# A change to a kernel

A Trainium2 kernel in raw Bass. Each change is traced through the code before it is run; then its result is given, and at the end why.

## The inputs

From the reference program:

~~~python
kernel_name = 'mk_adj_resnorm_d2_adj_r2_4a912c'
~~~

The reference program's inputs, by name, type and shape:

~~~text
x: float32 [5120, 64]
adj: float32 [5120, 5120]
L0_gnn_W_u: float32 [64, 64]
L0_gnn_diag_u: float32 [2048]
L0_gnn_par_u: float32 [2]
L0_gnn_W_i: float32 [64, 64]
L0_gnn_diag_i: float32 [3072]
L0_gnn_par_i: float32 [2]
L0_gnn_ln_gamma: float32 [64]
L0_gnn_ln_beta: float32 [64]
L1_gnn_t: float32 [1]
L1_gnn_B: float32 [64, 64]
L1_gnn_W1: float32 [65, 128]
L1_gnn_b1: float32 [128]
L1_gnn_W2: float32 [128, 64]
L1_gnn_b2: float32 [64]
~~~

## The kernel

This version passes the check below.

~~~python
from contextlib import ExitStack
import concourse.bass as bass
from concourse import mybir
F32 = mybir.dt.float32
F32R = mybir.dt.float32r
ALU = mybir.AluOpType
ACT = mybir.ActivationFunctionType
AX = mybir.AxisListType
P = 128
D = 64
N = 5120
T = N // P
H = 128
USERS = 2048
LN_EPS = 1e-5
W = 512
NB = N // W
CH = W // P
G = 4
NG = T // G
RAW = NG // 2
HN = G * P // 2
WC = W // 2
TURN_AT = {0: 2, 5: 7, 9: 9}
VGROUPS = sorted(TURN_AT)
PGROUPS = [g for g in range(NG) if g not in TURN_AT]
NV, NP = len(VGROUPS), len(PGROUPS)
HALVES = 2
RQ = HALVES * NV
QC = W // 4
RB1 = G * P // HALVES // 32
H_FREE = 2
X_PARTS = [G, 3 * G, 6 * G, T]
ROUNDS = NG + 4
BLK = 32
Q = P // BLK
ROWS2 = 256
RB = ROWS2 // BLK
NG2 = N // ROWS2
PIECES = 2
QW = N // PIECES // Q
SETS = N // P
SETS_P = SETS // PIECES
SLOTS = 4
TJ = 10
TPP = SETS_P // TJ
TBUF = 3
ZB = 8
G2 = ROWS2 // P
OC = D + 1
BANK_YT = 0
BANK_T = 2
BANK_Y = BANK_T + 3
BANK_P2 = 6
BANK_XST, BANK_E = 6, 7
BANK_H = 2
BANK_X1T, BANK_HID, BANK_Z, BANK_U = 4, 5, 0, 1
BANK_ZM = 2
BANK_ACC = 6
BANK_OUT = 1
def build(nc, x, adj, W_u, diag_u, par_u, W_i, diag_i, par_i, ln_gamma, ln_beta, t, B, W1, b1, W2, b2, out):
    ctx = ExitStack()
    with ctx:
        def sb(name, shape, dt=F32, scope=ctx):
            return scope.enter_context(nc.sbuf_tensor(name, shape, dt))
        def sem(name):
            return ctx.enter_context(nc.semaphore(name))
        ps = ctx.enter_context(nc.psum_tensor("ps", [P, 8, 512], F32))
        ident = sb("ident", [P, P])
        X = sb("X", [P, T, D])
        hT = sb("hT", [P, N])
        diag = sb("diag", [P, T])
        wu = sb("wu", [D, D])
        wi = sb("wi", [D, D])
        pars = sb("pars", [P, 4])
        pp = sb("pp", [P, 2])
        gam = sb("gam", [P, D])
        bet = sb("bet", [P, D])
        b2r = sb("b2r", [P, D])
        diag_rows = sb("diag_rows", [T, P])
        Bs = sb("Bs", [D, D])
        BTs = sb("BTs", [D, D])
        w1 = sb("w1", [D, H])
        w1t = sb("w1t", [P, 1])
        b1c = sb("b1c", [P, 1])
        tc = sb("tc", [P, 1])
        hbias = sb("hbias", [P, 1])
        w2 = sb("w2", [H, D])
        minus_half = sb("minus_half", [P, G])
        add_halves = sb("add_halves", [P, D])
        centre = sb("centre", [P, 2, D])
        BTc = sb("BTc", [D, D])
        w2c = sb("w2c", [H, D])
        b2c = sb("b2c", [P, D])
        csum = sb("csum", [P, 3])
        out_sel = sb("out_sel", [P, OC])
        y = sb("y", [P, 2, CH, D])
        hid = sb("hid", [P, G * P])
        accT = sb("accT", [P, 2, ROWS2])
        with ExitStack() as first:
            raw = sb("raw", [P, RAW, G, W], scope=first)
            rawq = sb("rawq", [P, RQ, RB1, QC], scope=first)
            AT = sb("AT", [P, NP, CH, G * P], scope=first)
            VT = sb("VT", [P, NV, CH, G * P], scope=first)
            E = sb("E", [P, T, D], scope=first)
            yT = sb("yT", [P, 2, W], scope=first)
        xs = hT[:, 0:2 * G * D].rearrange("p (s t d) -> p s t d", s=2, d=D)
        xsT = hT[0:D, 2 * G * D:2 * G * D + G * P]
        SCRATCH = 2 * G * D + G * P
        with ExitStack() as second:
            Z = sb("Z", [P, T, D], scope=second)
            Zm = sb("Zm", [P, SETS, D], scope=second)
            xS = sb("xS", [D, SETS, Q, BLK], scope=second)
            raw2 = sb("raw2", [P, SLOTS, RB, QW], scope=second)
            tt = sb("tt", [P, TBUF, TJ, ROWS2], scope=second)
            a = sb("a", [P, 2, G, D], scope=second)
            sq = sb("sq", [P, 2, G, D + 1], scope=second)
            sums = sb("sums", [P, G], scope=second)
            sqsum = sb("sqsum", [P, 2, G], scope=second)
            rstd = sb("rstd", [P, 2, G], scope=second)
            x1 = sb("x1", [P, 2, G, D], scope=second)
            ot = sb("ot", [P, G2, OC], scope=second)
            oz = sb("oz", [P, G2, D], scope=second)
            o = sb("o", [P, G2, D], scope=second)
            osq = sb("osq", [P, G2, D], scope=second)
            ovar = sb("ovar", [P, 3, G2], scope=second)
            eps_t = sb("eps_t", [P, G2], scope=second)
        R = X
        xT = hT[0:D, :]
        e_consts_in, consts_in = sem("e_consts_in"), sem("consts_in")
        x_in = [sem(f"x_in{i}") for i in range(len(X_PARTS))]
        diag_turned, diag_made, B_turned, BT_made = sem("diag_turned"), sem("diag_made"), sem("B_turned"), sem("BT_made")
        raw_in = [sem(f"raw_in{s}") for s in range(RAW)]
        id_zero, id_made = sem("id_zero"), sem("id_made")
        pp_made, hb_made = sem("pp_made"), sem("hb_made")
        xs_made, xs_turned, xsT_copied, e_mm, e_made = (sem(n) for n in ("xs_made", "xs_turned", "xsT_copied", "e_mm", "e_made"))
        x_doubled, base_made = sem("x_doubled"), sem("base_made")
        hT_zeroed = sem("hT_zeroed")
        t_done, at_ready = sem("t_done"), sem("at_ready")
        rawq_in = [sem(f"rawq_in{c}") for c in range(RQ)]
        vt_made = sem("vt_made")
        p1_done, yT_copied, y_turned = sem("p1_done"), sem("yT_copied"), sem("y_turned")
        y_ready = sem("y_ready")
        p2_done, h_added = sem("p2_done"), sem("h_added")
        add_made, centre_made, eps_set = sem("add_made"), sem("centre_made"), sem("eps_set")
        h_centred, sq1_made, sq1_summed, rstd1_ready, h_scaled = (
            sem(n) for n in ("h_centred", "sq1_made", "sq1_summed", "rstd1_ready", "h_scaled"))
        sq2_made, sq2_summed, rstd2_ready = sem("sq2_made"), sem("sq2_summed"), sem("rstd2_ready")
        a_ready, a_summed, a_centred, x1_ready = (sem(n) for n in ("a_ready", "a_summed", "a_centred", "x1_ready"))
        half_made, orstd_ready = sem("half_made"), sem("orstd_ready")
        x1_turned, xT_copied, z_mm, hid_mm, hid_made, u_mm = (
            sem(n) for n in ("x1_turned", "xT_copied", "z_mm", "hid_mm", "hid_made", "u_mm"))
        x1b_made, z_copied, r_ready = (sem(n) for n in ("x1b_made", "z_copied", "r_ready"))
        csums_made, cent_made, sel_made, ones_set = sem("csums_made"), sem("cent_made"), sem("sel_made"), sem("ones_set")
        xS_copied = sem("xS_copied")
        zm_mm, zm_copied = sem("zm_mm"), sem("zm_copied")
        raw2_sp = [sem(f"raw2_sp{c}") for c in range(SLOTS)]
        raw2_act = [sem(f"raw2_act{c}") for c in range(SLOTS)]
        tt_made, tt_read = sem("tt_made"), sem("tt_read")
        acc_copied, o_turned, ot_made = sem("acc_copied"), sem("o_turned"), sem("ot_made")
        oz_made, o_part, o_made, o_squared = sem("oz_made"), sem("o_part"), sem("o_made"), sem("o_squared")
        ovar_made, orstd_made, out_made = sem("ovar_made"), sem("orstd_made"), sem("out_made")
        stored = sem("stored")
        adj_cols = adj.rearrange("(g r p) c -> p g r c", r=G, p=P)
        out_v = out.rearrange("(t p) d -> p t d", p=P)
        adj_v = adj.rearrange("(m b r) c -> r m b c", b=RB1, r=BLK)
        x_v = x.rearrange("(t p) d -> p t d", p=P)
        UT = USERS // P
        E_CONSTS, CONSTS = 7, 8
        RSTD_SCALE = float(D) ** 0.5
        def quarter(n, q):
            m, c = n // PIECES, n % PIECES
            rows = adj[m * ROWS2:(m + 1) * ROWS2, (c * Q + q) * QW:(c * Q + q + 1) * QW]
            return rows.rearrange("(b r) c -> r b c", r=BLK)
        def load_quarter(eng, n, q, landed):
            eng.dma_start(raw2[q * BLK:(q + 1) * BLK, n % SLOTS, :, :], quarter(n, q)).then_inc(landed, 16)
        def load_vgroup(eng, J, first_col, v, quarters, landed):
            for h in range(HALVES):
                u = HALVES * v + h
                slot = u % RQ
                if not (isinstance(J, int) and HALVES * NV * J + u < RQ):
                    eng.wait_ge(vt_made, HALVES * NV * J + u - RQ + 1)
                for q in quarters:
                    src = adj_v[:, VGROUPS[v] * HALVES + h, :, bass.ds(first_col + q * QC, QC)]
                    eng.dma_start(rawq[q * BLK:(q + 1) * BLK, slot, :, :], src).then_inc(landed[slot], 16)
        def vgroup_in(eng, J, u, landed):
            eng.wait_ge(landed[u % RQ], 16 * Q * (HALVES * NV // RQ * J + u // RQ + 1))
        def wait_slot(eng, n):
            if n >= SLOTS:
                eng.wait_ge(tt_made, TPP * (n - SLOTS + 1))
            else:
                if n == 0:
                    eng.wait_ge(vt_made, HALVES * NV * NB)
                eng.wait_ge(p2_done, 2 * (NG * (NB - 1) + (0, 4, 7, 10)[n]))
        def set_runs(g):
            runs, b = [], 0
            while b < G * Q:
                c, rest = divmod(g * G * Q + b, Q * SETS_P)
                q, j = divmod(rest, SETS_P)
                end = min(G * Q, b + SETS_P - j)
                runs.append((b, end, c * SETS_P + j, q))
                b = end
            return runs
        RUNS = [len(set_runs(g)) for g in range(NG)]
        def acc(m):
            return ps[:, BANK_ACC + m % 2, 0:ROWS2]
        block = ctx.enter_context(nc.Block())
        @block.sync
        def _(sp):
            def load_x(i):
                tiles = slice(X_PARTS[i - 1] if i else 0, X_PARTS[i])
                sp.dma_start(X[:, tiles, :], x_v[:, tiles, :]).then_inc(x_in[i], 16)
            def load_consts():
                with nc.allow_non_contiguous_dma("small constants, once"):
                    for dst, src in (
                        (gam[:, :], ln_gamma.partition_broadcast(P)),
                        (b2r[:, :], b2.partition_broadcast(P)),
                        (Bs[:, :], B),
                        (w1[:, :], W1[0:D, :]),
                        (w1t[:, :], W1[D:D + 1, :].rearrange("a h -> h a")),
                        (b1c[:, :], b1.rearrange("(h a) -> h a", a=1)),
                        (tc[:, :], t.partition_broadcast(P)),
                        (w2[:, :], W2),
                    ):
                        sp.dma_start(dst, src).then_inc(consts_in, 16)
            def load_block(J, peeled):
                first_col = J * W if peeled else sp.snap(J * W)
                for g in range(NG):
                    if peeled and 1 <= g < len(X_PARTS):
                        load_x(g)
                    if peeled and g == NG // 2:
                        load_consts()
                    s = g % RAW
                    if not peeled:
                        sp.wait_ge(p1_done, 2 * (NG * J + g - RAW + 1))
                    elif g >= RAW:
                        sp.wait_ge(p1_done, 2 * (g - RAW + 1))
                    sp.dma_start(raw[:, s, :, :], adj_cols[:, g, :, bass.ds(first_col, W)]).then_inc(raw_in[s], 16)
            load_x(0)
            with nc.allow_non_contiguous_dma("small constants, once"):
                sp.dma_start(wu[:, :], W_u).then_inc(e_consts_in, 16)
                sp.dma_start(wi[:, :], W_i).then_inc(e_consts_in, 16)
                sp.dma_start(pars[:, 0:2], par_u.partition_broadcast(P)).then_inc(e_consts_in, 16)
            load_block(0, True)
            with sp.Fori(1, NB) as J:
                load_block(J, False)
            def store(m):
                sp.wait_ge(out_made, m + 1)
                sp.dma_start(out_v[:, m * G2:(m + 1) * G2, :], R[:, m * G2:(m + 1) * G2, :]).then_inc(stored, 16)
            for n in range(PIECES * NG2):
                wait_slot(sp, n)
                for q in (0, 1):
                    load_quarter(sp, n, q, raw2_sp[n % SLOTS])
                if n % PIECES == PIECES - 1 and n // PIECES >= 4:
                    store(n // PIECES - 4)
            for m in range(NG2 - 4, NG2):
                store(m)
            sp.wait_ge(stored, 16 * NG2)
        @block.scalar
        def _(act):
            with nc.allow_non_contiguous_dma("small constants, once"):
                for dst, src in (
                    (diag_rows[0:UT, :], diag_u.rearrange("(t p) -> t p", p=P)),
                    (diag_rows[UT:T, :], diag_i.rearrange("(t p) -> t p", p=P)),
                    (pars[:, 2:4], par_i.partition_broadcast(P)),
                    (bet[:, :], ln_beta.partition_broadcast(P)),
                ):
                    act.dma_start(dst, src).then_inc(e_consts_in, 16)
            def copy_xsT(g):
                act.wait_ge(xs_turned, g + 1)
                if g:
                    act.wait_ge(e_mm, g)
                act.copy(xsT, ps[0:D, BANK_XST, :]).then_inc(xsT_copied, 1)
            def copy_yT(J):
                act.wait_ge(p1_done, 2 * NG * J)
                act.copy(yT[:, 0, :].rearrange("p (c w) -> p c w", c=2), ps[:, BANK_YT:BANK_YT + 2, 0:WC]).then_inc(yT_copied, 1)
                by_quarter = yT[:, 1, :].rearrange("p (j q c) -> p q j c", q=Q, c=BLK)
                for c in range(2):
                    act.copy(by_quarter[:, 2 * c:2 * c + 2, :, :],
                             ps[:, BANK_YT + c, 0:WC].rearrange("p (q j c) -> p q j c", q=2, c=BLK)).then_inc(yT_copied, 1)
            def copy_y(J):
                act.wait_ge(y_turned, J)
                act.copy(y[:, :, :, :], ps[:, BANK_Y, :].rearrange("p (v k d) -> p v k d", v=2, d=D)).then_inc(y_ready, 1)
            def keep_tiles(J, peeled):
                first_col = J * W if peeled else act.snap(J * W)
                if not peeled:
                    load_vgroup(act, J, first_col, 0, (0, 2, 1, 3), rawq_in)
                    copy_yT(J)
                    copy_y(J)
                for g in range(NG):
                    if peeled and g + 2 < NG:
                        copy_xsT(g + 2)
                    if g in PGROUPS:
                        n = NP * J + PGROUPS.index(g)
                        if not peeled:
                            act.wait_ge(p2_done, 2 * (NG * (J - 1) + g + 1))
                        for u in range(2):
                            act.wait_ge(t_done, 2 * n + u + 1)
                            b0 = BANK_T + 2 * u
                            act.copy(AT[:, PGROUPS.index(g), 2 * u:2 * u + 2, :],
                                     ps[:, b0:b0 + 2, :]).then_inc(at_ready, 1)
                    if peeled and g == 0:
                        load_vgroup(act, 0, 0, 0, (0, 2, 1, 3), rawq_in)
                    if g == 2:
                        load_vgroup(act, J, first_col, 1, (0, 2, 1, 3), rawq_in)
                    if g == 4:
                        load_vgroup(act, J, first_col, 2, (0, 2, 1, 3), rawq_in)
            copy_xsT(0)
            copy_xsT(1)
            keep_tiles(0, True)
            with act.Fori(1, NB) as J:
                keep_tiles(J, False)
            copy_yT(NB)
            copy_y(NB)
            for i in range(ROUNDS):
                if 3 <= i < NG + 3:
                    g = i - 3
                    act.wait_ge(x1_turned, g + 1)
                    act.copy(xT[:, g * G * P:(g + 1) * G * P], ps[0:D, BANK_X1T, :]).then_inc(xT_copied, 1)
                    for b0, b1, set0, q in set_runs(g):
                        act.copy(xS[:, set0:set0 + b1 - b0, q, :],
                                 ps[0:D, BANK_X1T, b0 * BLK:b1 * BLK].rearrange("k (j c) -> k j c", c=BLK)).then_inc(xS_copied, 1)
                if i < NG:
                    act.wait_ge(h_centred, i + 1)
                    if i == 0:
                        act.wait_ge(eps_set, 2)
                    else:
                        act.wait_ge(sq1_summed, i)
                    hv = ps[:, BANK_H + i % 2, :].rearrange("p (t w d) -> p t w d", w=2, d=D)
                    act.square(sq[:, 0, :, 0:D], hv[:, :, 0, :]).then_inc(sq1_made, 1)
                if 1 <= i < NG + 1:
                    g = i - 1
                    act.wait_ge(a_centred, g + 1)
                    if g >= 1:
                        act.wait_ge(sq2_summed, g)
                    act.square(sq[:, 1, :, 0:D], a[:, g % 2, :, :]).then_inc(sq2_made, 1)
                if 3 <= i < NG + 3:
                    g = i - 3
                    tiles = slice(g * G, (g + 1) * G)
                    zv = ps[:, BANK_Z, 0:G * D].rearrange("p (t d) -> p t d", d=D)
                    act.wait_ge(z_mm, g + 1)
                    act.copy(Z[:, tiles, :], zv).then_inc(z_copied, 1)
                    act.wait_ge(hid_mm, g + 1)
                    if g == 0:
                        act.wait_ge(hb_made, 1)
                    else:
                        act.wait_ge(u_mm, g)
                    act.activation(hid[:, :], ps[:, BANK_HID, :], ACT.Tanh, bias=hbias[:, 0:1]).then_inc(hid_made, 1)
            def load_piece(n):
                wait_slot(act, n)
                for q in (2, 3):
                    load_quarter(act, n, q, raw2_act[n % SLOTS])
            for n in range(SLOTS):
                load_piece(n)
            for b in range(SETS // ZB):
                act.wait_ge(zm_mm, b + 1)
                act.copy(Zm[:, b * ZB:(b + 1) * ZB, 0:D - 1],
                         ps[:, BANK_ZM + b % 2, :].rearrange("p (s d) -> p s d", d=D)[:, :, 0:D - 1]).then_inc(zm_copied, 1)
            def finish(m):
                act.wait_ge(tt_read, 2 * PIECES * TPP * (m + 1))
                if m >= 2:
                    act.wait_ge(o_turned, m - 1)
                act.copy(accT[:, m % 2, :], acc(m)).then_inc(acc_copied, 1)
                act.wait_ge(o_turned, m + 1)
                if m:
                    act.wait_ge(o_made, m)
                act.copy(ot[:, :, :], ps[:, BANK_OUT, 0:G2 * P].rearrange("p (r c) -> p r c", c=P)[:, :, 0:OC]).then_inc(ot_made, 1)
                act.wait_ge(o_made, m + 1)
                if m:
                    act.wait_ge(ovar_made, m)
                for r in range(G2):
                    act.activation(osq[:, r, :], o[:, r, :], ACT.Square, scale=float(D) ** -0.5,
                                   accum_out=ovar[:, 0, r:r + 1]).then_inc(o_squared, 1)
            for m in range(2, NG2):
                for c in range(PIECES):
                    load_piece(m * PIECES + c)
                finish(m - 2)
            finish(NG2 - 2)
            finish(NG2 - 1)
        @block.gpsimd
        def _(pool):
            pool.memset(ident[:, :], 0.0).then_inc(id_zero, 1)
            pool.wait_ge(id_zero, 1)
            pool.affine_select(out=ident[:, :], in_=ident[:, :], compare_op=ALU.not_equal, fill=1.0, base=0,
                               pattern=[[-1, P]], channel_multiplier=1).then_inc(id_made, 1)
            pool.wait_ge(id_made, 1)
            pool.tensor_tensor(add_halves[:, :], ident[:, 0:D], ident[:, D:2 * D], ALU.add).then_inc(add_made, 1)
            pool.memset(minus_half[:, :], -0.5).then_inc(half_made, 1)
            pool.memset(hT[:, SCRATCH:N], 0.0).then_inc(hT_zeroed, 1)
            for g in range(NG):
                xg = X[:, g * G:(g + 1) * G, :]
                pool.wait_ge(e_made, g + 1)
                pool.tensor_tensor(xg, xg, xg, ALU.add).then_inc(x_doubled, 1)
                pool.wait_ge(x_doubled, g + 1)
                pool.tensor_tensor(xg, xg, bet[:, :].unsqueeze(1).to_broadcast([P, G, D]), ALU.add).then_inc(base_made, 1)
            pool.wait_ge(p1_done, 2 * NB * NG)
            pool.wait_ge(y_turned, NB)
            pool.wait_ge(base_made, NG)
            pool.wait_ge(half_made, 1)
            pool.memset(sq[:, :, :, :], LN_EPS * D).then_inc(eps_set, 1)
            pool.memset(eps_t[:, :], LN_EPS).then_inc(eps_set, 1)
            pool.memset(Zm[:, :, D - 1:D], 1.0).then_inc(ones_set, 1)
            def rstd_of(ln, ready):
                pool.tensor_tensor(rstd[:, ln, :], sqsum[:, ln, :], minus_half[:, :], ALU.pow).then_inc(ready, 1)
            for i in range(NG + 2):
                if i >= 2:
                    g = i - 2
                    pool.wait_ge(x1_ready, g + 1)
                    if g == 0:
                        pool.wait_ge(cent_made, 3)
                    pool.tensor_tensor(R[:, g * G:(g + 1) * G, :], x1[:, g % 2, :, :],
                                       b2c[:, :].unsqueeze(1).to_broadcast([P, G, D]), ALU.add).then_inc(x1b_made, 1)
                if i < NG:
                    pool.wait_ge(sq1_summed, i + 1)
                    rstd_of(0, rstd1_ready)
                if 1 <= i < NG + 1:
                    pool.wait_ge(sq2_summed, i)
                    rstd_of(1, rstd2_ready)
            def finish(m):
                tiles = slice(m * G2, (m + 1) * G2)
                wide = [P, G2, D]
                if m == 0:
                    pool.wait_ge(z_copied, NG)
                    pool.wait_ge(r_ready, NG)
                    pool.wait_ge(eps_set, 2)
                pool.wait_ge(ot_made, m + 1)
                pool.tensor_tensor(oz[:, :, :], Z[:, tiles, :], ot[:, :, D:OC].to_broadcast(wide), ALU.mult).then_inc(oz_made, 1)
                pool.wait_ge(oz_made, m + 1)
                pool.tensor_tensor(oz[:, :, :], R[:, tiles, :], oz[:, :, :], ALU.subtract).then_inc(o_part, 1)
                pool.wait_ge(o_part, m + 1)
                if m:
                    pool.wait_ge(out_made, m)
                    pool.wait_ge(o_squared, G2 * m)
                pool.tensor_tensor(o[:, :, :], oz[:, :, :], ot[:, :, 0:D], ALU.add).then_inc(o_made, 1)
                pool.wait_ge(o_squared, G2 * (m + 1))
                pool.tensor_tensor(ovar[:, 1, :], ovar[:, 0, :], eps_t[:, :], ALU.add).then_inc(ovar_made, 1)
                pool.wait_ge(ovar_made, m + 1)
                pool.tensor_tensor(ovar[:, 2, :], ovar[:, 1, :], minus_half[:, 0:G2], ALU.pow).then_inc(orstd_made, 1)
                pool.wait_ge(orstd_made, m + 1)
                pool.tensor_tensor(R[:, tiles, :], o[:, :, :], ovar[:, 2, :].unsqueeze(2).to_broadcast(wide), ALU.mult).then_inc(out_made, 1)
            for m in range(NG2):
                finish(m)
        @block.vector
        def _(dve):
            dve.wait_ge(id_made, 1)
            dve.wait_ge(e_consts_in, 16 * E_CONSTS)
            dve.tensor_tensor(pp[:, :], pars[:, 0:4:2], pars[:, 1:4:2], ALU.mult).then_inc(pp_made, 1)
            dve.wait_ge(diag_turned, 1)
            dve.tensor_copy(diag[:, :], ps[:, BANK_E, 0:T]).then_inc(diag_made, 1)
            dve.wait_ge(diag_made, 1)
            def scale_x(g):
                if g * G in [0] + X_PARTS:
                    dve.wait_ge(x_in[([0] + X_PARTS).index(g * G)], 16)
                if g >= 2:
                    dve.wait_ge(xs_turned, g - 1)
                dve.tensor_tensor(xs[:, g % 2, :, :], X[:, g * G:(g + 1) * G, :],
                                  diag[:, g * G:(g + 1) * G].unsqueeze(2).to_broadcast([P, G, D]),
                                  ALU.mult).then_inc(xs_made, 1)
            def make_e(g):
                who = 0 if g * G < UT else 1
                dve.wait_ge(e_mm, g + 1)
                if g == 0:
                    dve.wait_ge(pp_made, 1)
                dve.scalar_tensor_tensor(E[:, g * G:(g + 1) * G, :].rearrange("p t d -> p (t d)"), ps[:, BANK_E, 0:G * D],
                                         pp[:, who:who + 1], X[:, g * G:(g + 1) * G, :].rearrange("p t d -> p (t d)"),
                                         ALU.mult, ALU.add).then_inc(e_made, 1)
            scale_x(0)
            scale_x(1)
            def turn_vgroup(J, v):
                for h in range(HALVES):
                    u = HALVES * v + h
                    vgroup_in(dve, J, u, rawq_in)
                    blocks = rawq[:, u % RQ, :, :].rearrange("p b (j c) -> p j b c", c=BLK)
                    rows = slice(h * RB1 * BLK, (h + 1) * RB1 * BLK)
                    dve.transpose(VT[:, v, :, rows].rearrange("p j (b r) -> p j b r", r=BLK), blocks).then_inc(vt_made, 1)
            def add_h(J, g):
                dve.wait_ge(p2_done, 2 * (NG * (J - 1) + g + 1))
                cols = hT[:, g * G * P:(g + 1) * G * P]
                dve.tensor_tensor(cols, cols, ps[:, BANK_P2 + g % 2, :], ALU.add).then_inc(h_added, 1)
            def make_consts():
                dve.wait_ge(consts_in, 16 * CONSTS)
                dve.scalar_tensor_tensor(hbias[:, :], w1t[:, :], tc[:, 0:1], b1c[:, :], ALU.mult, ALU.add).then_inc(hb_made, 1)
                dve.wait_ge(add_made, 1)
                dve.tensor_scalar(centre[:, 0, :], add_halves[:, :], -1.0 / D, None, ALU.add).then_inc(centre_made, 1)
                dve.wait_ge(centre_made, 1)
                dve.tensor_tensor(centre[:, 1, :], centre[:, 0, :], gam[:, :], ALU.mult).then_inc(centre_made, 1)
            make_e(0)
            scale_x(2)
            for g in range(NG - 1):
                make_e(g + 1)
                if g == NG // 2:
                    make_consts()
                if g + 3 < NG:
                    scale_x(g + 3)
                for v in range(NV - 1):
                    if TURN_AT[VGROUPS[v]] == g:
                        turn_vgroup(0, v)
                if g + 2 == NG:
                    dve.wait_ge(e_made, NG)
                    dve.memset(hT[:, 0:SCRATCH // 2], 0.0).then_inc(h_added, 1)
                    dve.memset(hT[:, SCRATCH // 2:SCRATCH], 0.0).then_inc(h_added, 1)
            dve.wait_ge(B_turned, 1)
            dve.tensor_copy(BTs[:, :], ps[0:D, BANK_E, 0:D]).then_inc(BT_made, 1)
            dve.wait_ge(BT_made, 1)
            for i, part in enumerate((BTs[:, :], w2[:, :], b2r[:, :])):
                dve.tensor_reduce(csum[0:part.shape[0], i:i + 1], part, AX.X, ALU.add).then_inc(csums_made, 1)
            dve.wait_ge(csums_made, 3)
            for i, (dst, part) in enumerate(((BTc[:, :], BTs[:, :]), (w2c[:, :], w2[:, :]), (b2c[:, :], b2r[:, :]))):
                rows = part.shape[0]
                dve.scalar_tensor_tensor(dst, csum[0:rows, i:i + 1].to_broadcast([rows, D]), -1.0 / D, part,
                                         ALU.mult, ALU.add).then_inc(cent_made, 1)
            dve.tensor_copy(out_sel[:, 0:D - 1], add_halves[:, 0:D - 1]).then_inc(sel_made, 1)
            dve.tensor_scalar(out_sel[:, D - 1:D], add_halves[:, D - 1:D], -1.0, None, ALU.add).then_inc(sel_made, 1)
            dve.tensor_copy(out_sel[:, D:OC], add_halves[:, D - 1:D]).then_inc(sel_made, 1)
            turn_vgroup(0, NV - 1)
            dve.wait_ge(hT_zeroed, 1)
            dve.wait_ge(h_added, H_FREE)
            def block_work(J):
                for g in range(NG):
                    add_h(J, g)
                    for v in range(NV):
                        if TURN_AT[VGROUPS[v]] == g:
                            turn_vgroup(J, v)
            with dve.Fori(1, NB) as J:
                block_work(J)
            def inner_sum(dst, src):
                return dve.tensor_reduce(dst, src, AX.X, ALU.add)
            wide = [P, G, D]
            add_h(NB, 0)
            for i in range(ROUNDS):
                if 1 <= i < NG + 1:
                    g = i - 1
                    ag = a[:, g % 2, :, :]
                    hv = ps[:, BANK_H + g % 2, :].rearrange("p (t w d) -> p t w d", w=2, d=D)
                    dve.wait_ge(rstd1_ready, g + 1)
                    if g >= 2:
                        dve.wait_ge(x1_ready, g - 1)
                    dve.scalar_tensor_tensor(ag, hv[:, :, 1, :], RSTD_SCALE,
                                             rstd[:, 0, :].unsqueeze(2).to_broadcast(wide),
                                             ALU.mult, ALU.mult).then_inc(h_scaled, 1)
                    dve.wait_ge(h_scaled, g + 1)
                    dve.tensor_tensor(ag, ag, X[:, g * G:(g + 1) * G, :], ALU.add).then_inc(a_ready, 1)
                if 1 <= i < NG + 1:
                    dve.wait_ge(a_ready, i)
                    inner_sum(sums[:, :], ag).then_inc(a_summed, 1)
                if 2 <= i < NG + 2:
                    g = i - 2
                    dve.wait_ge(rstd2_ready, g + 1)
                    if g >= 2:
                        dve.wait_ge(x1b_made, g - 1)
                        dve.wait_ge(x1_turned, g - 1)
                    dve.scalar_tensor_tensor(x1[:, g % 2, :, :], a[:, g % 2, :, :], -RSTD_SCALE,
                                             rstd[:, 1, :].unsqueeze(2).to_broadcast(wide),
                                             ALU.mult, ALU.mult).then_inc(x1_ready, 1)
                if 1 <= i < NG + 1:
                    dve.wait_ge(a_summed, i)
                    dve.scalar_tensor_tensor(ag, sums[:, :].unsqueeze(2).to_broadcast(wide), 1.0 / D, ag,
                                             ALU.mult, ALU.subtract).then_inc(a_centred, 1)
                if i + 1 < NG:
                    add_h(NB, i + 1)
                if i < NG:
                    dve.wait_ge(sq1_made, i + 1)
                    inner_sum(sqsum[:, 0, :], sq[:, 0, :, :]).then_inc(sq1_summed, 1)
                if i >= 4:
                    g = i - 4
                    dve.wait_ge(u_mm, g + 1)
                    dve.wait_ge(x1b_made, g + 1)
                    rg = R[:, g * G:(g + 1) * G, :]
                    dve.tensor_tensor(rg, rg, ps[:, BANK_U, 0:G * D].rearrange("p (t d) -> p t d", d=D),
                                      ALU.add).then_inc(r_ready, 1)
                if 1 <= i < NG + 1:
                    dve.wait_ge(sq2_made, i)
                    inner_sum(sqsum[:, 1, :], sq[:, 1, :, :]).then_inc(sq2_summed, 1)
            for n in range(PIECES * NG2):
                slot = n % SLOTS
                dve.wait_ge(raw2_sp[slot], 32 * (n // SLOTS + 1))
                dve.wait_ge(raw2_act[slot], 32 * (n // SLOTS + 1))
                if n == 0:
                    dve.wait_ge(p2_done, 2 * NG * NB)
                for h in range(TPP):
                    v = n * TPP + h
                    if v >= TBUF:
                        dve.wait_ge(tt_read, 2 * (v - TBUF + 1))
                    blocks = raw2[:, slot, :, h * TJ * BLK:(h + 1) * TJ * BLK].rearrange("p b (j c) -> p j b c", c=BLK)
                    dve.transpose(tt[:, v % TBUF, :, :].rearrange("p j (b r) -> p j b r", r=BLK), blocks).then_inc(tt_made, 1)
        @block.tensor
        def _(pe):
            pe.wait_ge(id_made, 1)
            pe.wait_ge(e_consts_in, 16 * E_CONSTS)
            pe.transpose(ps[:, BANK_E, 0:T], diag_rows[:, :], ident[0:T, 0:T]).then_inc(diag_turned, 1)
            def turn_xs(g):
                pe.wait_ge(xs_made, g + 1)
                if g:
                    pe.wait_ge(xsT_copied, g)
                for r in range(G):
                    ins = pe.transpose(ps[0:D, BANK_XST, r * P:(r + 1) * P], xs[:, g % 2, r, :], ident[:, :])
                ins.then_inc(xs_turned, 1)
            def mm_e(g):
                pe.wait_ge(xsT_copied, g + 1)
                if g:
                    pe.wait_ge(e_made, g)
                else:
                    pe.wait_ge(diag_made, 1)
                w = wu if g * G < UT else wi
                for r in range(G):
                    ins = pe.matmul(ps[:, BANK_E, r * D:(r + 1) * D], xsT[:, r * P:(r + 1) * P], w[:, :],
                                    start=True, stop=True)
                ins.then_inc(e_mm, 1)
            turn_xs(0)
            mm_e(0)
            turn_xs(1)
            def turn_tiles(J, g, peeled):
                i = PGROUPS.index(g)
                n = NP * J + i
                raw_ready(J, g)
                for u in range(2):
                    if not peeled or i:
                        pe.wait_ge(at_ready, 2 * n + u - 1)
                    for k in (2 * u, 2 * u + 1):
                        for r in range(G):
                            ins = pe.transpose(ps[:, BANK_T + k, r * P:(r + 1) * P],
                                               raw[:, g % RAW, r, k * P:(k + 1) * P], ident[:, :])
                    ins.then_inc(t_done, 1)
            def raw_ready(J, g):
                pe.wait_ge(raw_in[g % RAW], 16 * (NG // RAW * J + g // RAW + 1))
            def mm_y(J, g):
                raw_ready(J, g)
                for r in range(0, G, 2):
                    for c in range(2):
                        for half in range(2):
                            i = g * G + r + half
                            ins = pe.matmul(ps[half * D:(half + 1) * D, BANK_YT + c, 0:WC], E[:, i, :],
                                            raw[:, g % RAW, r + half, c * WC:(c + 1) * WC],
                                            start=(i < 2), stop=(i >= T - 2))
                            if r == G - 2 and c == 1:
                                ins.then_inc(p1_done, 1)
            def turn_y(J):
                pe.wait_ge(at_ready, 2 * NP * J)
                for v in range(2):
                    pe.wait_ge(yT_copied, 3 * J + 2 * v - 2)
                    for k in range(CH):
                        ins = pe.matmul(ps[:, BANK_Y, (v * CH + k) * D:(v * CH + k + 1) * D], yT[:, v, k * P:(k + 1) * P],
                                        add_halves[:, :], start=True, stop=True)
                ins.then_inc(y_turned, 1)
            def mm_h(J, g):
                if g == 0:
                    pe.wait_ge(y_ready, J)
                if g in PGROUPS:
                    i, v, src = PGROUPS.index(g), 0, AT
                    pe.wait_ge(at_ready, 2 * (NP * (J - 1) + i + 1))
                else:
                    i, v, src = VGROUPS.index(g), 1, VT
                    pe.wait_ge(vt_made, HALVES * (NV * (J - 1) + i + 1))
                pe.wait_ge(h_added, H_FREE + NG * (J - 1) + g - 1)
                for c in range(2):
                    for k in range(CH):
                        half = k % 2 * D
                        ins = pe.matmul(ps[half:half + D, BANK_P2 + g % 2, c * HN:(c + 1) * HN], y[:, v, k, :],
                                        src[:, i, k, c * HN:(c + 1) * HN], start=(k < 2), stop=(k >= CH - 2))
                        if c and k >= CH - 2:
                            ins.then_inc(p2_done, 1)
            def block_products(J):
                for g in range(NG):
                    if g in PGROUPS:
                        turn_tiles(J, g, False)
                    if g == 0:
                        turn_y(J)
                    if 0 < g < NG - 1:
                        mm_h(J, g)
                    mm_y(J, g)
                    if g in (0, NG - 1):
                        mm_h(J, g)
            for g in range(NG):
                if g + 1 < NG:
                    mm_e(g + 1)
                if g in PGROUPS:
                    turn_tiles(0, g, True)
                pe.wait_ge(e_made, g + 1)
                mm_y(0, g)
                if g + 2 < NG:
                    turn_xs(g + 2)
                elif g + 1 == NG:
                    pe.wait_ge(consts_in, 16 * CONSTS)
                    pe.transpose(ps[0:D, BANK_E, 0:D], Bs[:, :], ident[0:D, 0:D]).then_inc(B_turned, 1)
            pe.wait_ge(centre_made, 2)
            pe.wait_ge(cent_made, 3)
            pe.wait_ge(sel_made, 3)
            with pe.Fori(1, NB) as J:
                block_products(J)
            turn_y(NB)
            def centre_h(g):
                pe.wait_ge(h_added, H_FREE + NG * (NB - 1) + g + 1)
                if g >= 2:
                    pe.wait_ge(h_scaled, g - 1)
                elif g == 0:
                    pe.wait_ge(at_ready, 2 * NB * NP)
                for r in range(G):
                    i = g * G + r
                    ins = pe.matmul(ps[:, BANK_H + g % 2, r * P:(r + 1) * P], hT[:, i * P:(i + 1) * P],
                                    centre[:, :, :].rearrange("p w d -> p (w d)"), start=True, stop=True)
                ins.then_inc(h_centred, 1)
            def turn_x1(g):
                pe.wait_ge(x1_ready, g + 1)
                if g:
                    pe.wait_ge(xT_copied, g)
                    pe.wait_ge(xS_copied, sum(RUNS[:g]))
                for r in range(G):
                    ins = pe.transpose(ps[0:D, BANK_X1T, r * P:(r + 1) * P], x1[:, g % 2, r, :], ident[:, :])
                ins.then_inc(x1_turned, 1)
            def mm_z(g):
                pe.wait_ge(xT_copied, g + 1)
                if g:
                    pe.wait_ge(z_copied, g)
                for r in range(G):
                    ins = pe.matmul(ps[:, BANK_Z, r * D:(r + 1) * D], xT[:, (g * G + r) * P:(g * G + r + 1) * P], BTc[:, :],
                                    start=True, stop=True)
                ins.then_inc(z_mm, 1)
                if g:
                    pe.wait_ge(hid_made, g)
                pe.matmul(ps[:, BANK_HID, :], w1[:, :], xT[:, g * G * P:(g + 1) * G * P],
                          start=True, stop=True).then_inc(hid_mm, 1)
            def mm_u(g):
                pe.wait_ge(hid_made, g + 1)
                if g:
                    pe.wait_ge(r_ready, g)
                for r in range(G):
                    ins = pe.matmul(ps[:, BANK_U, r * D:(r + 1) * D], hid[:, r * P:(r + 1) * P], w2c[:, :],
                                    start=True, stop=True)
                ins.then_inc(u_mm, 1)
            mm_h(NB, 0)
            mm_h(NB, 1)
            for i in range(ROUNDS):
                if 3 <= i < NG + 3:
                    turn_x1(i - 3)
                if i < NG:
                    centre_h(i)
                if i >= 4:
                    mm_u(i - 4)
                if i + 2 < NG:
                    mm_h(NB, i + 2)
                if 3 <= i < NG + 3:
                    mm_z(i - 3)
            def make_zm(b):
                if b >= 2:
                    pe.wait_ge(zm_copied, b - 1)
                for i in range(ZB):
                    ins = pe.matmul(ps[:, BANK_ZM + b % 2, i * D:(i + 1) * D],
                                    xS[:, b * ZB + i, :, :].rearrange("k q c -> k (q c)"), BTc[:, :], start=True, stop=True)
                ins.then_inc(zm_mm, 1)
            def turn_out(m):
                pe.wait_ge(acc_copied, m + 1)
                if m:
                    pe.wait_ge(ot_made, m)
                for r in range(G2):
                    ins = pe.matmul(ps[:, BANK_OUT, r * P:r * P + OC], accT[:, m % 2, r * P:(r + 1) * P], out_sel[:, :],
                                    start=True, stop=True)
                ins.then_inc(o_turned, 1)
            pe.wait_ge(xS_copied, sum(RUNS))
            pe.wait_ge(h_scaled, NG)
            pe.wait_ge(sq1_made, NG)
            for b in range(SETS // ZB):
                make_zm(b)
            pe.wait_ge(r_ready, NG)
            pe.wait_ge(h_added, H_FREE + NG * NB)
            pe.wait_ge(ones_set, 1)
            pe.wait_ge(zm_copied, SETS // ZB)
            for m in range(NG2):
                if m >= 2:
                    pe.wait_ge(acc_copied, m - 1)
                for t in range(PIECES * TPP):
                    v = m * PIECES * TPP + t
                    pe.wait_ge(tt_made, v + 1)
                    for i in range(TJ):
                        k = t * TJ + i
                        half = k % 2 * D
                        ins = pe.matmul(acc(m)[half:half + D, :], Zm[:, k, :], tt[:, v % TBUF, i, :],
                                        start=(k < 2), stop=(k >= SETS - 2))
                        if i >= TJ - 2:
                            ins.then_inc(tt_read, 1)
                    if t == 1 and m:
                        turn_out(m - 1)
            turn_out(NG2 - 1)
_INS = ["x", "adj", "L0_gnn_W_u", "L0_gnn_diag_u", "L0_gnn_par_u", "L0_gnn_W_i", "L0_gnn_diag_i", "L0_gnn_par_i",
        "L0_gnn_ln_gamma", "L0_gnn_ln_beta", "L1_gnn_t", "L1_gnn_B", "L1_gnn_W1", "L1_gnn_b1", "L1_gnn_W2", "L1_gnn_b2"]
def kernel(**inputs):
    import numpy as _np
    import concourse.bacc as _bacc
    from concourse import mybir as _mybir
    from concourse.bass_utils import run_bass_kernel_spmd as _run
    nc = _bacc.Bacc("TRN2", target_bir_lowering=False, num_devices=1)
    arrays, args = {}, []
    for name in _INS:
        a = _np.ascontiguousarray(inputs[name])
        arrays[f"in_{name}_dram"] = a
        args.append(nc.dram_tensor(f"in_{name}_dram", a.shape, _mybir.dt.from_np(a.dtype), kind="ExternalInput").ap())
    args.append(nc.dram_tensor("out_0_dram", (N, D), F32, kind="ExternalOutput").ap())
    build(nc, *args)
    r = _run(nc, [arrays], core_ids=[0])
    return r.results[0]["out_0_dram"]
~~~

## The check

Each version is built for the chip and then run in the instruction-level simulator with its race detector on. The run must end, and the outputs must be finite and agree with the reference within bounds. A version can fail by a data race, a semaphore race, a deadlock, NaN or inf, wrong values, a read of memory that it has not written, or a refusal by the build. The simulator fills memory that was never written with NaN and refuses most reads of bytes that still belong to an earlier tile.

## Change 1, to the kernel above

~~~diff
--- before.py
+++ after.py
@@ -21,14 +21,18 @@
 RAW = NG // 2
 HN = G * P // 2
 WC = W // 2
-TURN_AT = {0: 2, 5: 7, 9: 9}
+TURN_AT = {0: 1, 3: 4, 6: 7, 9: 9}
 VGROUPS = sorted(TURN_AT)
 PGROUPS = [g for g in range(NG) if g not in TURN_AT]
 NV, NP = len(VGROUPS), len(PGROUPS)
 HALVES = 2
-RQ = HALVES * NV
+RQ = 4
+LOAD_AT = {2: (4, 5), 5: (6, 7)}
 QC = W // 4
-RB1 = G * P // HALVES // 32
+HROWS = G * P // HALVES
+RB1 = HROWS // 32
+SHARES = 8
+RI1 = 32 // SHARES
 H_FREE = 2
 X_PARTS = [G, 3 * G, 6 * G, T]
 ROUNDS = NG + 4
@@ -163,7 +167,6 @@
         stored = sem("stored")
         adj_cols = adj.rearrange("(g r p) c -> p g r c", r=G, p=P)
         out_v = out.rearrange("(t p) d -> p t d", p=P)
-        adj_v = adj.rearrange("(m b r) c -> r m b c", b=RB1, r=BLK)
         x_v = x.rearrange("(t p) d -> p t d", p=P)
         UT = USERS // P
         E_CONSTS, CONSTS = 7, 8
@@ -174,17 +177,17 @@
             return rows.rearrange("(b r) c -> r b c", r=BLK)
         def load_quarter(eng, n, q, landed):
             eng.dma_start(raw2[q * BLK:(q + 1) * BLK, n % SLOTS, :, :], quarter(n, q)).then_inc(landed, 16)
-        def load_vgroup(eng, J, first_col, v, quarters, landed):
-            for h in range(HALVES):
-                u = HALVES * v + h
-                slot = u % RQ
-                if not (isinstance(J, int) and HALVES * NV * J + u < RQ):
-                    eng.wait_ge(vt_made, HALVES * NV * J + u - RQ + 1)
-                for q in quarters:
-                    src = adj_v[:, VGROUPS[v] * HALVES + h, :, bass.ds(first_col + q * QC, QC)]
-                    eng.dma_start(rawq[q * BLK:(q + 1) * BLK, slot, :, :], src).then_inc(landed[slot], 16)
-        def vgroup_in(eng, J, u, landed):
-            eng.wait_ge(landed[u % RQ], 16 * Q * (HALVES * NV // RQ * J + u // RQ + 1))
+        def load_unit(eng, J, first_col, u):
+            g, h = VGROUPS[u // HALVES], u % HALVES
+            slot = u % RQ
+            if not (isinstance(J, int) and HALVES * NV * J + u < RQ):
+                eng.wait_ge(vt_made, HALVES * NV * J + u - RQ + 1)
+            rows = slice((g * HALVES + h) * HROWS, (g * HALVES + h + 1) * HROWS)
+            for q in (0, 2, 1, 3):
+                src = adj[rows, bass.ds(first_col + q * QC, QC)].rearrange("(x e) c -> e x c", e=SHARES)
+                eng.dma_start(rawq[q * BLK:(q + 1) * BLK, slot, :, :], src).then_inc(rawq_in[slot], 16)
+        def unit_in(eng, J, u):
+            eng.wait_ge(rawq_in[u % RQ], 16 * Q * (HALVES * NV // RQ * J + u // RQ + 1))
         def wait_slot(eng, n):
             if n >= SLOTS:
                 eng.wait_ge(tt_made, TPP * (n - SLOTS + 1))
@@ -282,9 +285,7 @@
                 act.wait_ge(y_turned, J)
                 act.copy(y[:, :, :, :], ps[:, BANK_Y, :].rearrange("p (v k d) -> p v k d", v=2, d=D)).then_inc(y_ready, 1)
             def keep_tiles(J, peeled):
-                first_col = J * W if peeled else act.snap(J * W)
                 if not peeled:
-                    load_vgroup(act, J, first_col, 0, (0, 2, 1, 3), rawq_in)
                     copy_yT(J)
                     copy_y(J)
                 for g in range(NG):
@@ -299,12 +300,6 @@
                             b0 = BANK_T + 2 * u
                             act.copy(AT[:, PGROUPS.index(g), 2 * u:2 * u + 2, :],
                                      ps[:, b0:b0 + 2, :]).then_inc(at_ready, 1)
-                    if peeled and g == 0:
-                        load_vgroup(act, 0, 0, 0, (0, 2, 1, 3), rawq_in)
-                    if g == 2:
-                        load_vgroup(act, J, first_col, 1, (0, 2, 1, 3), rawq_in)
-                    if g == 4:
-                        load_vgroup(act, J, first_col, 2, (0, 2, 1, 3), rawq_in)
             copy_xsT(0)
             copy_xsT(1)
             keep_tiles(0, True)
@@ -386,6 +381,8 @@
             pool.wait_ge(id_made, 1)
             pool.tensor_tensor(add_halves[:, :], ident[:, 0:D], ident[:, D:2 * D], ALU.add).then_inc(add_made, 1)
             pool.memset(minus_half[:, :], -0.5).then_inc(half_made, 1)
+            for u in range(min(RQ, HALVES * NV)):
+                load_unit(pool, 0, 0, u)
             pool.memset(hT[:, SCRATCH:N], 0.0).then_inc(hT_zeroed, 1)
             for g in range(NG):
                 xg = X[:, g * G:(g + 1) * G, :]
@@ -393,6 +390,12 @@
                 pool.tensor_tensor(xg, xg, xg, ALU.add).then_inc(x_doubled, 1)
                 pool.wait_ge(x_doubled, g + 1)
                 pool.tensor_tensor(xg, xg, bet[:, :].unsqueeze(1).to_broadcast([P, G, D]), ALU.add).then_inc(base_made, 1)
+                for u in LOAD_AT.get(g, ()):
+                    load_unit(pool, 0, 0, u)
+            with pool.Fori(1, NB) as J:
+                first_col = pool.snap(J * W)
+                for u in range(HALVES * NV):
+                    load_unit(pool, J, first_col, u)
             pool.wait_ge(p1_done, 2 * NB * NG)
             pool.wait_ge(y_turned, NB)
             pool.wait_ge(base_made, NG)
@@ -469,14 +472,21 @@
             def turn_vgroup(J, v):
                 for h in range(HALVES):
                     u = HALVES * v + h
-                    vgroup_in(dve, J, u, rawq_in)
+                    unit_in(dve, J, u)
                     blocks = rawq[:, u % RQ, :, :].rearrange("p b (j c) -> p j b c", c=BLK)
                     rows = slice(h * RB1 * BLK, (h + 1) * RB1 * BLK)
                     dve.transpose(VT[:, v, :, rows].rearrange("p j (b r) -> p j b r", r=BLK), blocks).then_inc(vt_made, 1)
             def add_h(J, g):
                 dve.wait_ge(p2_done, 2 * (NG * (J - 1) + g + 1))
-                cols = hT[:, g * G * P:(g + 1) * G * P]
-                dve.tensor_tensor(cols, cols, ps[:, BANK_P2 + g % 2, :], ALU.add).then_inc(h_added, 1)
+                if g in PGROUPS:
+                    cols = hT[:, g * G * P:(g + 1) * G * P]
+                    dve.tensor_tensor(cols, cols, ps[:, BANK_P2 + g % 2, :], ALU.add).then_inc(h_added, 1)
+                else:
+                    for h in range(HALVES):
+                        cols = hT[:, g * G * P + h * HROWS:g * G * P + (h + 1) * HROWS].rearrange("p (i b e) -> p i b e", i=RI1, b=RB1)
+                        sums_h = ps[:, BANK_P2 + g % 2, h * HROWS:(h + 1) * HROWS].rearrange("p (b e i) -> p i b e", b=RB1, i=RI1)
+                        ins = dve.tensor_tensor(cols, cols, sums_h, ALU.add)
+                    ins.then_inc(h_added, 1)
             def make_consts():
                 dve.wait_ge(consts_in, 16 * CONSTS)
                 dve.scalar_tensor_tensor(hbias[:, :], w1t[:, :], tc[:, 0:1], b1c[:, :], ALU.mult, ALU.add).then_inc(hb_made, 1)
~~~

### Trace

**Step 1. Hunks in order.**
- Constants: V groups become {0,3,6,9}, so NV=4, PGROUPS=[1,2,4,5,7,8] and NP=6. `RQ` becomes 4 (was 6). `LOAD_AT`, `HROWS`=256, `SHARES`=8 and `RI1`=4 are new; RB1 stays 8. `rawq`, `AT` and `VT` change size through these.
- `adj_v` is removed.
- `load_vgroup`/`vgroup_in` become `load_unit`/`unit_in`, with a different row order, on `rawq`, `rawq_in` and `vt_made`.
- ScalarE: all its `rawq` loads and `first_col` go.
- GpSimd: units 0..3 load before the hT memset, units 4..7 inside the g loop, and a Fori loads 8 units per J.
- VectorE: `turn_vgroup` uses `unit_in`; `add_h` splits V groups into two permuted adds from BANK_P2 into hT.

**Step 2. Row order through the load.**
The source is `"(x e) c -> e x c"`, shape [8,32,128]; the destination is [32,8,128]. Both hold 32768 elements. Matching in stream order, p*8+b = e*32+x gives e=p//4 and x=(p%4)*8+b. The row is x*8+e = 64i+8b+e, with i=p%4. Transposition puts block b, partition p at column 32b+p = 32b+4e+i. `add_h` reads `(b e i)` and writes `(i b e)`: row 64i+8b+e takes column 32b+4e+i. The values agree. The Trainium skill's DMA page lets the two access patterns have different slowest dims (k divides both); whether the builder takes unequal shapes is not printed. Dim 0 of the SBUF side steps partitions one at a time, so that side is legal.

**Step 3. The new add operands.**
`sums_h` has free steps 1, 32, 4 with counts 4, 8, 8: three free dims, fp32, one PSUM input. The in-place hT view is the same range in and out. `h_added` still rises once per group, on the second instruction of a strict FIFO engine. The count H_FREE+10(J-1)+g-1 stays right. Bank P2 reuse by PE waits for that increment.

**Step 4. Slot semaphores.**
Is `unit_in` met by the right loads? Eight units over four slots give two rounds per block. J=0: u=0 waits 64, u=4 waits 128. J=5, u=6: 64*(10+1+1)=768. J=9, u=7: 64*20=1280, the total. Reloading slot u%4 first waits for `vt_made` ≥ 8J+u-3, and VectorE makes that increment only after the slot's previous full count. Only one unit per slot is in flight, so no mixed count arises.

**Step 5. Can Pool and VectorE block each other?**
Pool at g=2 waits for `vt_made` 1 and 2. VectorE turns v=0 at loop g=1 after `make_e(2)`, needing units 0 and 1, already issued. Pool at g=5 waits for 3 and 4; v=1 is turned at g=4. Units 4,5 serve v=2 at g=7, and 6,7 serve v=3 after the loop. In J=1, u=0 waits for 5 and u=4 waits for 9, which is the first turn of that block. In J=9, u=7 waits for 76. Pool's earlier `base_made` work is already issued and nothing inside the Fori waits for it. No cycle appears.

**Step 6. VT reuse.**
Unit pairs are turned at g=1,4,7,9, after `add_h(J, g)` has waited for `p2_done` covering groups 0,3,6,9. `mm_h` for group 9 waits for `vt_made` ≥ 2(4(J-1)+4)=8J, reached in the previous block. This is ordered.

**Step 7. Memory shared between the scopes.**
The `second` tensors reuse the bytes of `first`. Which buffers now lie under them? Bytes per partition, from the common base:
- first: raw 0..40960 (5*4*512*4); rawq 16384, ..57344; AT 6*8192, ..106496; VT 4*8192, ..139264; E ..149504; yT ..153600.
- second: Z ..10240; Zm ..20480; xS ..40960; raw2 4*20480, ..122880; tt 30720, ..153600; a, sq and the rest lie above.

Before the change rawq ended at 65536, so raw2 slot 0 (40960..61440) lay wholly in rawq. Slot 1 covered the rawq tail and AT 0,1 (groups 1,2). Slot 2 reached AT index 4 (group 6). The numbers `(0, 4, 7, 10)[n]` fit that layout. The total footprint is unchanged, since second sets the maximum.

**Step 8. Slot 0 after the change.**
Slot 0, 40960..61440, now covers rawq to 57344 and then 4096 bytes of AT: index 0, k=0 and 1. Index 0 is group 1. Its last reader is `mm_h(NB, 1)`, `src[:, i, k, ...]`. `wait_slot(sp, 0)` asks for `vt_made` ≥ 2*4*10=80 and `p2_done` ≥ 2*(90+0)=180. `p2_done` is 180 after `mm_h(9, 9)`; `mm_h(10, 1)` completes at 184. `vt_made` reaches 80 at the last turn of block 9, after `add_h(9, 9)`, which also waited for 180. Is there some other hold on SP? Its stream leaves `load_block(9)`, whose largest p1 wait is 2*(90+9-5+1)=190, and goes straight to `wait_slot(sp, 0)`. The quarters q=0,1 then write partitions 0..63 of slot 0. PE meanwhile runs `turn_y(NB)`, `mm_h(NB, 0)` and `mm_h(NB, 1)`. Nothing orders that DMA with the matmul reading AT index 0.

**Step 9. The other slots.**
Slot 1, 61440..81920, covers the rest of AT 0 and AT 1,2; index 2 is group 4, needing 2*(90+5)=190, while the wait is 188. Slot 2, 81920..102400, reaches half of AT 5, group 8, needing 198 against 194. Slot 3 covers the tail of AT 5 and VT 0,1, with wait 200, which suffices. ScalarE's quarters come after all its rounds, so SP is the offender. tt lies over VT 2,3, E and yT; the n=0 wait of `p2_done` ≥ 200 on VectorE covers those.

**Step 10. Other moved accesses.**
Pool's Zm memset falls on raw, and it waits for `p1_done` ≥ 200. sq and eps_t are above every first tensor. Those hold.

**Step 11. Weighing.**
The permutation, slot counts and handshakes hold. The unequal DMA shapes are a small build risk. The shrunken `rawq` moved AT beneath raw2 slots 0 to 2 while the release counts stayed. The forecast is a data race: SP's first raw2 load against PE's read of AT index 0 in `mm_h(NB, 1)`. It is unordered on every schedule, and the detector should report it before any output comparison.

Verdict before the run: it fails with a data race (chance of passing: 4 in 100).

### Result

The version failed with a data race.

~~~text
RaceCondition: Single-core race (core 0)
WRITE(raw2) without proper synchronization with prior op READ(AT) which is PE instruction #2651, but this WRITE is only synchronized with PE instructions through #2634. The current op is SDMA packets on HWDGE queue of SP (qSPDynamicHW) engines 0,1,2,3,4,5,6,7,8,9,10,11,12,13,14,15 (#115 on engine 0).
Prior Instruction I-3092 :  PE Matmult wait:S[h_added]>=92 out=[dt.float32@ps_set+3584:[[4096, 64], [1, 256]]] in=[dt.float32@AT_set:[[12288, 128], [1, 256]], dt.float32@y_set:[[512, 128], [1, 64]]] start_tensor_calc=True stop_tensor_calc=False tile_size=(128, 64) tile_position=(0, 0) 
Current Instruction I-191 :  SP DMACopy wait:S[p2_done]>=180 out=[dt.float32@raw2_set:[[20480, 32], [640, 8], [1, 640]]] in=[dt.float32@in_adj_dram_set:[[5120, 32], [163840, 8], [1, 640]]] queue=qSPDynamicHW mode=Copy oob_is_err=True cce_op=AluOpType.bypass single_packet=False ant_dge_precooked=True  update:S[raw2_sp0]+=16
~~~

## Trying a fix

Step 8 found this: I-191 is slot 0's load waiting for `p2_done` 180, and PE #2651 is `mm_h(10, 1)`, whose wait is `h_added` 92, reading AT index 0. Step 9's slots 1 and 2 need the same repair: releases after groups 1, 4 and 8.

~~~diff
--- before.py
+++ after.py
@@ -195,5 +195,5 @@
                 if n == 0:
                     eng.wait_ge(vt_made, HALVES * NV * NB)
-                eng.wait_ge(p2_done, 2 * (NG * (NB - 1) + (0, 4, 7, 10)[n]))
+                eng.wait_ge(p2_done, 2 * (NG * (NB - 1) + (2, 5, 9, 10)[n]))
         def set_runs(g):
             runs, b = [], 0
~~~

The waits become 184, 190, 198 and 200, each reached only after the last AT or VT group under its slot has been read. No step of the last block needs these loads, so the later waits add no cycle, and no buffer changes size. The remaining risk is a fault hidden behind the race, chiefly wrong values from the permuted unequal DMA shapes; the recounted order in step 2 makes that small. Chance of passing: 90 in 100.

The patched version passed the check.

The pass confirms that the new waits close the race, and the build and outputs now pass with the permuted loads too; it was not run on a chip. The patch cures the fault and keeps every part of the change. It gives up early starts for slots 0 to 2 that were unsafe. Slots 1 and 2 were mended from the byte map; no run tested their counts alone.

## Why change 1 failed

The rule comes from the code and the message: scoped tensors share bytes, so a reuse must be ordered after the last use of the bytes beneath it. In the original kernel slot 0 lay wholly in `rawq`, and the `vt_made` wait protected it. A chip could compute wrong values (not run): the engines are independent, and this DMA may overwrite `AT` before PE reads it.

The trace in hindsight. The forecast was right. Step 7's byte map and step 8's comparison of the release count with the last reader decided it. Step 9's further shortfalls were real by the code though the message names neither; the patched version raises both counts. Slot 3 keeps 200, although group 8, the last reader under it, is done at 198. Step 2 left the builder's view of the unequal DMA shapes open; the patched version keeps those loads, so build and simulator accept them, and the row permutation and the slot counts hold there as well.

To carry over. When a change resizes or moves a buffer in a scope whose bytes a later scope reuses, or changes which step uses it last, lay out both scopes in bytes again and check each hard-coded release count against the last use of the bytes now under each slot.
